# A change to a kernel

A Trainium2 kernel in raw Bass. Each change is traced through the code before it is run; then its result is given, and at the end why.

## The inputs

The reference program's inputs, by name, type and shape:

~~~text
L0_attn_x: float32 [1, 8192, 512]
L0_attn_Wq: float32 [512, 512]
L0_attn_Wk: float32 [512, 512]
L0_attn_Wv: float32 [512, 512]
L0_attn_Wf1: float32 [512, 32]
L0_attn_Wf2: float32 [32, 512]
L0_attn_Wg: float32 [512, 16]
L0_attn_Wo1: float32 [512, 32]
L0_attn_Wo2: float32 [32, 512]
L0_attn_ln_w: float32 [512]
L0_attn_Wout: float32 [512, 512]
L0_ffn_kernel: bfloat16 [512, 512]
L0_ffn_input_scale: float32 [1]
L0_ffn_kernel_scale: float32 [1]
L0_ffn_bias: bfloat16 [512]
~~~

## The kernel

This version passes the check below. Parts that the changes do not touch are left out, as marked.

~~~python
import concourse.bass as bass
from concourse import mybir
from contextlib import ExitStack
F32 = mybir.dt.float32
BF16 = mybir.dt.bfloat16
U32 = mybir.dt.uint32
ALU = mybir.AluOpType
ACT = mybir.ActivationFunctionType
P = 128
T = 8192
D = 512
KD = D // P
HD = 32
H = D // HD
NG = D // P
HG = H // NG
CH = 16
SUB = CH // 2
MI = 2 * CH
NCH = T // CH
BT = 512
QT = 2048
NQ = T // QT
UN = QT // CH
PT = 256
PU = PT // CH
NP = QT // PT
RC = 8
# ... lines 29 to 32 left out
NSRC = 5
RGAM = HD * RC
RQ0 = RGAM + RC
RAQ = RQ0 + CH * RC
RW = RAQ + CH * RC
# ... lines 38 to 43 left out
        self.sem, self.per = sem, per
    def at(self, n, c):
        return n * self.per + c
class Chain:
    def __init__(self, eng, sem, n, per):
        self.eng, self.sem, self.n, self.per, self.c = eng, sem, n, per, 0
    def tick(self, ins):
        self.c += 1
        ins.then_inc(self.sem, 1)
        return self.c
    def wait(self, c=None):
        self.eng.wait_ge(self.sem, self.n * self.per + (self.c if c is None else c) + 1)
    def link(self, ins):
        self.tick(ins)
        self.wait()
    def end(self):
        assert self.c == self.per, (self.c, self.per)
# ... lines 61 to 75 left out
def program(nc, x_d, Wq_d, Wk_d, Wv_d, Wf1_d, Wf2_d, Wg_d, Wo1_d, Wo2_d, lnw_d, Wout_d,
# ... lines 77 to 79 left out
    scratch = {m: nc.dram_tensor(f"{m}_scr", shape, F32).ap() for m, shape in dict(
        src=(NQ * NG, P, NSRC, QT),
        rec=(NQ * NG, P, UN // RC, RW),
        lv=(NQ * NG, P, NP, 2 * PU * MI),
        uw=(NQ * NG, P, UN // RC, 2 * HD * RC),
# ... lines 85 to 93 left out
        for has_q, q0, q1 in ((False, 0, 2), (True, 2, NQ)):
# ... lines 95 to 99 left out
def make_constants(nc, top):
    ident = top.enter_context(nc.sbuf_tensor("ident", [P, P], F32))
# ... lines 102 to 126 left out
def project(nc, sems, ctx, consts, scratch, x_r, out_r, Wq_d, Wk_d, Wv_d, Wf1_d, Wf2_d, Wg_d,
            kern_d, sin_d, sk_d, bias_d, has_q, q0, q1):
    tag = "pq" if has_q else "p"
    def sb(name, shape, dt=F32):
        return ctx.enter_context(nc.sbuf_tensor(f"{tag}_{name}", shape, dt))
    def sem(name):
        return sems.new(nc, f"{tag}_{name}")
    NT = BT // P
    NB = QT // BT
# ... lines 136 to 161 left out
    psD = [ctx.enter_context(nc.psum_tensor(f"{tag}_psD{i}", [P, 512], F32)) for i in range(4)]
# ... lines 163 to 166 left out
    x_in = [sem(f"x_in{b}") for b in range(2)]
# ... lines 168 to 201 left out
    passed_sp, passed_dve, passed_pool = (sem(f"passed_{e}") for e in ("sp", "dve", "pool"))
    sems.prime(nc)
    with nc.Block() as block:
# ... lines 205 to 229 left out
        def _(sp):
# ... lines 231 to 238 left out
            with sp.Fori(0, turns) as i:
                for s in range(NB):
# ... lines 241 to 244 left out
                    sp.dma_start(x[:, s % 2, :, :],
                                 x_r[bass.ds(row, BT), :].rearrange("(j p) d -> p j d", p=P)).then_inc(x_in[s % 2], 16)
# ... lines 247 to 249 left out
            for sm in (stored_y, stored_k, stored_a, stored_v, stored_lf) + ((stored_q,) if has_q else ()):
                sp.wait_ge(sm, 16 * turns * NB + 1)
        @block.gpsimd
        def _(pool):
            pool.sem_inc(yo_ready.sem, NT)
            with pool.Fori(0, turns) as i:
                for s in range(NB):
# ... lines 257 to 266 left out
                    pool.tensor_scalar(vq[:], xb[:], rsc[:, 0:1], None, ALU.mult).then_inc(v_scaled.sem, 1)
# ... lines 268 to 271 left out
                    pool.tensor_tensor(k2[:], kr[:], kr[:], ALU.mult).then_inc(k_sq.sem, 1)
# ... lines 273 to 275 left out
                    pool.tensor_tensor(kn[:], kr[:], kss[:], ALU.mult).then_inc(kn_ready.sem, 1)
                    pool.wait_ge(stored_y, n * 16 + 1)
                    for j in range(NT):
                        pool.wait_ge(yb_ready.sem, yb_ready.at(n, j + 1) + 1)
                        ch.link(pool.tensor_tensor(yb[:, j], yb[:, j], bias[:], ALU.add))
                        pool.tensor_tensor(yo[:, j], yb[:, j], x[:, b, j], ALU.add).then_inc(yo_ready.sem, 1)
                    ch.end()
        @block.scalar
        def _(act):
            act.sem_inc(act_free.sem, 3)
            act.wait_ge(setup, 1 + 1)
            with act.Fori(0, turns) as i:
                for s in range(NB):
# ... lines 289 to 305 left out
                    act.sem_inc(xnT_ready.sem, 1)
# ... lines 307 to 314 left out
                    act.sem_inc(silu_k.sem, 1)
# ... lines 316 to 319 left out
                    act.sem_inc(silu_v.sem, 1)
                    if has_q:
# ... lines 322 to 325 left out
                        act.sem_inc(silu_q.sem, 1)
# ... lines 327 to 340 left out
                    for j in range(NT):
# ... lines 342 to 346 left out
                        act.sem_inc(yb_ready.sem, 1)
# ... lines 348 to 350 left out
        def _(dve):
            ns = [0]
            def slink(ins):
                ns[0] += 1
                ins.then_inc(kern_steps, 1)
                dve.wait_ge(kern_steps, ns[0] + 1)
            dve.sem_inc(dve_free.sem, 3)
# ... lines 358 to 362 left out
            dve.sem_inc(setup, 1)
# ... lines 364 to 369 left out
            dve.sem_inc(kern_ready, 1)
            with dve.Fori(0, turns) as i:
                for s in range(NB):
# ... lines 373 to 380 left out
                    dve.wait_ge(x_in[b], (i * (NB // 2) + s // 2) * 16 + 16 + 1)
# ... lines 382 to 390 left out
                    dve.sem_inc(var_ready.sem, 1)
# ... lines 392 to 397 left out
                    for j in range(NT):
                        dve.tensor_scalar(xn[:, j, :], x[:, b, j, :], mv[:, j, 0:1], rs[:, j:j + 1],
                                          ALU.subtract, ALU.mult).then_inc(xn_ready.sem, 1)
# ... lines 401 to 403 left out
                    dve.tensor_scalar(cq[:], cq[:], FP8_MIN, FP8_MAGIC, ALU.max, ALU.mult).then_inc(cq_ready.sem, 1)
# ... lines 405 to 408 left out
                    dve.sem_inc(z_ready.sem, 1)
# ... lines 410 to 419 left out
                    dve.sem_inc(kss_ready.sem, 1)
                    dve.wait_ge(kn_ready.sem, kn_ready.at(n, 1) + 1)
                    dve.wait_ge(stored_a, n * 16 + 1)
                    for g in range(NG):
                        dve.tensor_tensor(av[:, g, :], bank()[:], kn[:, g, :], ALU.mult).then_inc(dve_free.sem, 1)
                    dve.wait_ge(dve_free.sem, dve_free.at(n, 12 + 3) + 1)
                    dve.sem_inc(a_ready.sem, 1)
                    ch.end()
        @block.tensor
        def _(pe):
            pe.wait_ge(loaded, NLOAD * 16 + 1)
            pe.wait_ge(kern_ready, 1 + 1)
            with pe.Fori(0, turns) as i:
                for s in range(NB):
# ... lines 434 to 445 left out
                    for kd in range(KD):
                        ps = bank_a()
                        for j in range(NT):
                            last = nc.tensor.transpose(ps[:, j * P:(j + 1) * P], xn[:, j, kd * P:(kd + 1) * P], ident[:])
                        last.then_inc(act_psum.sem, 1)
                    pe.wait_ge(xnT_ready.sem, xnT_ready.at(n, 1) + 1)
                    def product(ps, w, rows):
                        for kd in range(KD):
                            last = nc.tensor.matmul(ps[0:rows, :], w(kd), xnT[:, b, kd, :],
# ... lines 455 to 461 left out
                    for g in range(NG):
                        ps = bank_d()
# ... lines 464 to 466 left out
                    for g in range(NG):
                        ps = bank_d()
# ... lines 469 to 471 left out
                    for g in range(NG):
                        ps = bank_d()
# ... lines 474 to 476 left out
                    for j in range(NT):
                        ps = bank_a()
                        for kd in range(KD):
                            last = nc.tensor.matmul(ps[:], xq[:, kd, j * P:(j + 1) * P], kq[:, kd, :],
                                                    start=(kd == 0), stop=(kd == KD - 1))
                        last.then_inc(act_psum.sem, 1)
                    assert ja[0] == JA and jd[0] == JD
NSC = 2.0 ** 20
NBIAS = 10.0 * 0.6931471805599453
def chunks(nc, sems, ctx, consts, scratch):
    def sb(name, shape, dt=F32):
        return ctx.enter_context(nc.sbuf_tensor(f"c_{name}", shape, dt))
    def sem(name):
        return sems.new(nc, f"c_{name}")
    ident = consts["ident"]
# ... lines 492 to 498 stand in the diff
    dm, he = sb("dm", [P, 2, W]), sb("he", [P, 2, W])
    en, ff = sb("en", [P, PT, 2]), sb("ff", [P, PT, 2])
    LQ = MI + CH
    LQS = LQ + CH + SUB
    NMOV = 96
    lqx = sb("lqx", [P, 2, (PU + 1) * LQS])
    lqv = lqx[:].rearrange("p b (u x) -> p b u x", x=LQS)[:, :, 0:PU]
    lq, lq8 = lqv[:, :, :, 0:LQ], lqv[:, :, :, LQ:LQS]
    rr = sb("rr", [P, 2, MI, 2, PU])
    l0, re = sb("l0", [P, PU, MI]), sb("re", [P, PU, MI])
# ... lines 509 to 515 stand in the diff
    cst = sb("cstk", [P, UN, CH])
    ttr = sb("ttr", [P, NP, MI, PU])
    tl = sb("tl", [P, MI, HG, MI])
    lmask = sb("lmask", [P, CH, CH])
    wsb = sb("wsb", [P, 2, PU, HD])
    uwsb = sb("uwsb", [P, 2, RG, 2 * HD * RC])
    qmask, cmask = sb("qmask", [P, CH]), sb("cmask", [P, SUB])
    HD_DVE = 2
    tmpd = sb("tmpd", [P, HD_DVE, CH * (CH - 1)])
    tmpg = sb("tmpg", [P, HG - HD_DVE, CH * (CH - 1)])
    def ps(name, banks):
        return ctx.enter_context(nc.psum_tensor(f"c_{name}", [P, banks * 512], F32))
    psD, psC = ([ps(f"{m}{i}", n) for i in range(2)] for m, n in (("psD", 2), ("psC", 1)))
    psL = psC
    psW = ps("psW", 2)
    dslot = [t[:].rearrange("p (a x) -> p a x", a=RG)[:, :, 0:RC * LQ].rearrange("p a (r x) -> p a r x", r=RC) for t in psD]
    cslot = [t[:, 0:PU * (CH + SUB)].rearrange("p (u x) -> p u x", u=PU) for t in psC]
    wslot = psW[:].rearrange("p (u x) -> p u x", x=2 * HD)
    ITEMS = NQ * NG
# ... lines 535 to 542 stand in the diff
    rows_l, rows_ready, tm_ready = sem("left_rows_ready"), sem("rows_ready"), sem("row_major_ready")
    prods = sem("products_full")
    prods_free = sem("products_free")
    aq_free = sem("q_products_read")
    lanes, lanes_free = sem("lane_banks_full"), sem("lane_banks_free")
    mats, solved, tt_ready = sem("matrices_ready"), sem("solved"), sem("inverse_ready")
    uw, uw_free = sem("uw_full"), sem("uw_read")
    wt_ready = sem("w_transposed")
    setup, pool_setup = sem("setup"), sem("pool_setup")
    front_steps, back_steps, q_steps = sem("dve_front_steps"), sem("dve_back_steps"), sem("dve_q_steps")
    dve_solve, pool_solve = sem("dve_solve_steps"), sem("pool_solve_steps")
# ... lines 554 to 559 stand in the diff
        for i in range(2):
            body(i, False, True, i > 0, False)
        return [(2, NOQ, False), (NOQ, ITEMS, True)]
    def run(eng, body):
        for a, b, has_q in turns(body):
            with eng.Fori(a, b) as i:
# ... lines 566 to 577 stand in the diff
            t = tmp[:, 0:nh, 0:below * left].rearrange("p h (b l) -> p h b l", l=left)
# ... lines 579 to 597 stand in the diff
                settle(sp, passed_sp)
                sp.wait_ge(prods, j + 1 + 1)
                settle(sp, passed_sp)
                for h in range(HG):
                    r = slice(h * HD, (h + 1) * HD)
                    sp.dma_start(bda[r, p % 2, h], rr[r, p % 2]).then_inc(bdr_in[p % 2], 16)
            def out_right(i, p, has_q):
                j = i * NP + p
                sp.wait_ge(tm_ready, j + 1 + 1)
                settle(sp, passed_sp)
                sp.dma_start(scratch["lv"][bass.ds(i, 1), :, p, :].rearrange("a p x -> p (a x)"),
                             lv[:, p % 2].rearrange("p u m d -> p (u m d)")).then_inc(store1[p % 2], 16)
                if has_q:
                    sp.wait_ge(aq_free, (i - NOQ) * NP + p + 2 + 1)
                    settle(sp, passed_sp)
                rw = RW if has_q else RQ0
                sp.dma_start(scratch["rec"][bass.ds(i, 1), :, p * RG:(p + 1) * RG, 0:rw].rearrange("a p u c -> p (a u) c"),
                             rec[:, p % 2, :, 0:rw]).then_inc(store1[p % 2], 16)
            def bd_left(c, p):
                j = c * NP + p
                sp.wait_ge(uw, 2 * j + 1)
                settle(sp, passed_sp)
# ... lines 620 to 626 stand in the diff
                settle(sp, passed_sp)
                sp.dma_start(scratch["uw"][bass.ds(c, 1), :, p * RG:(p + 1) * RG, :].rearrange("a p u c -> p (a u) c"),
                             uwsb[:, p % 2]).then_inc(store2[p % 2], 16)
            def body(i, has_q, make, solve, out):
                if make:
# ... lines 632 to 656 stand in the diff
                sp.wait_ge(store1[b], ITEMS * (NP // 2) * 32 + 1)
                sp.wait_ge(store2[b], ITEMS * (NP // 2) * 16 + 1)
        @block.gpsimd
        def _(pool):
            n = [0]
            def link(ins):
# ... lines 663 to 669 stand in the diff
            link(pool.memset(keep[:, :, 0:1], 0.0))
            link(pool.affine_select(out=tl[:], in_=tl[:], compare_op=ALU.not_equal, fill=1.0, base=0,
                                    pattern=[[1, MI], [0, HG], [-1, MI]], channel_multiplier=0))
            link(pool.affine_select(out=lmask[:], in_=lmask[:], compare_op=ALU.is_gt, fill=0.0, base=0,
                                    pattern=[[1, CH], [-1, CH]], channel_multiplier=0))
            for h in range(HG):
                r = slice(h * HD, (h + 1) * HD)
                link(pool.affine_select(out=qmask[r], in_=qmask[r], compare_op=ALU.is_ge, fill=0.0, base=1,
                                        pattern=[[2, CH]], channel_multiplier=-1))
                link(pool.affine_select(out=qmask[r, SUB:CH], in_=qmask[r, SUB:CH], compare_op=ALU.is_ge, fill=0.0,
                                        base=-CH, pattern=[[0, SUB]], channel_multiplier=1))
                link(pool.affine_select(out=cmask[r], in_=cmask[r], compare_op=ALU.is_ge, fill=0.0,
                                        base=CH - 1, pattern=[[0, SUB]], channel_multiplier=-1))
# ... lines 683 to 710 stand in the diff
                        act.wait_ge(rows_ready, j + 1)
                        act.activation(en[:].rearrange("p t m -> p (t m)"), dm[:, b], ACT.Exp, scale=-1.0)
# ... lines 713 to 721 stand in the diff
                    for k in range(NB_BACK):
                        act.wait_ge(lanes, i * NL - NB_BACK + k + 1 + 1)
                        act.activation(ttr[:, :, 4 * k:4 * k + 4, :].rearrange("p a s u -> p s a u"),
                                       psL[k % 2][:].rearrange("p (s a u) -> p s a u", s=4, u=PU), ACT.Copy).then_inc(lanes_free, 1)
                    act.wait_ge(lanes_free, i * NL + 1 + 1)
                    act.sem_inc(tt_ready, 1)
                if make:
                    act.wait_ge(lanes_free, i * NL + NB_IN + 1 + 1)
                    for k in range(NB_X):
                        act.wait_ge(lanes, i * NL + NB_IN + k + 1 + 1)
                        s0 = CH + 4 * k
                        act.activation(tl[:, s0:s0 + 4, :, 0:CH],
                                       psL[k % 2][:].rearrange("p (s h r) -> p s h r", s=4, h=HG)[:, :, :, 0:CH], ACT.Copy)\
                           .then_inc(lanes_free, 1)
                    act.wait_ge(lanes_free, i * NL + NB_IN + NB_X + 1 + 1)
                    act.sem_inc(mats, 1)
            act.wait_ge(setup, 2 + 1)
            run(act, body)
# ... lines 740 to 746 stand in the diff
                j = i * NP + p
                b = p % 2
# ... lines 749 to 757 stand in the diff
                gmn = gm[:, b].rearrange("p (n s) m -> p n (s m)", s=SUB)
                mid = g8v[:, :, SUB // 2 - 1:SUB // 2].to_broadcast([P, NS, 2 * SUB])
                end = g8v[:, :, SUB - 1:SUB].to_broadcast([P, NS, 2 * SUB])
                ch.tick(dve.tensor_tensor(dm[:, b].rearrange("p (n s) -> p n s", n=NS), gmn, mid, ALU.subtract))
                ch.link(dve.tensor_tensor(he[:, b].rearrange("p (n s) -> p n s", n=NS), end, gmn, ALU.subtract))
                dve.sem_inc(gm_ready, 1)
                ch.end()
            def grouped(t):
                return t.rearrange("p (a r) t -> p a r t", r=RC)
            def back(i, p, has_q):
                j = i * NP + p
                b = p % 2
                ch = Chain(dve, back_steps, j, 3)
# ... lines 771 to 778 stand in the diff
                    return t.rearrange("p u (s m) -> p u s m", m=2)
                def v3t(t):
                    return t.rearrange("p (s m) u -> p u s m", m=2)
                def full(t):
                    return t.rearrange("p (u s) m -> p u s m", u=PU)
                rd, r8 = rr[:, b, :, 0, :], rr[:, b, 0:CH, 1, :]
                dve.tensor_tensor(v3t(rd), full(kk), full(en[:]), ALU.mult)
                dve.tensor_tensor(v3t(r8), half(kk, 0), half(hh, 0), ALU.mult)
                dve.tensor_tensor(v3(lq[:, b, :, 0:MI]), full(aa), full(ep), ALU.mult)
# ... lines 788 to 794 stand in the diff
                ch.link(dve.tensor_tensor(v3(lq8[:, b, :, 0:CH]), half(aa, 1), half(ff[:], 1), ALU.mult))
                dve.sem_inc(rows_l, 1)
                dve.tensor_tensor(v3(l0[:, :, 0:CH]), half(aa, 0), half(ff[:], 0), ALU.mult)
                dve.tensor_tensor(l0[:, :, CH:MI], lq8[:, b, :, 0:CH], gfirst.to_broadcast([P, PU, CH]), ALU.mult)
                dve.tensor_tensor(v3(re[:, :, CH:MI]), half(kk, 1), half(hh, 1), ALU.mult)
                ch.link(dve.tensor_tensor(re[:, :, 0:CH], r8.rearrange("p m u -> p u m"), gsec.to_broadcast([P, PU, CH]), ALU.mult))
                dve.wait_ge(store1[b], pair(i, p) * 32 + 1)
                if has_q:
                    q0v = rec[:, b, :, RQ0:RAQ].rearrange("p a (t r) -> p a r t", r=RC)
                    dve.tensor_tensor(q0v[:, :, :, 0:SUB], grouped(qv[:, :, 0:SUB]), grouped(ffq[:, :, 0:SUB]), ALU.mult)
                    dve.tensor_tensor(q0v[:, :, :, SUB:CH], grouped(lq8[:, b, :, CH:CH + SUB]),
                                      grouped(gfirst.to_broadcast([P, PU, SUB])), ALU.mult)
                dve.tensor_tensor(rec[:, b, :, RGAM:RQ0].unsqueeze(3), grouped(gfirst), grouped(gsec), ALU.mult)
                dve.wait_ge(vm_ready, j + 1 + 1)
                dve.transpose(lv[:, b, :, 0, :], l0[:])
                dve.transpose(lv[:, b, :, 1, :], vm[:].rearrange("p (u t) m -> p u (t m)", u=PU))
                for a in range(RG):
                    last = dve.transpose(rec[:, b, a, 0:RGAM].rearrange("p (c r) -> p r c", r=RC), re[:, a * RC:(a + 1) * RC, :])
                ch.link(last)
# ... lines 814 to 820 stand in the diff
                for a in range(RG):
                    last = dve.transpose(uwsb[:, p % 2, a, HD * RC:].rearrange("p (m r) -> p r m", r=RC),
                                         wsb[:, p % 2, a * RC:(a + 1) * RC, :])
                last.then_inc(wt_ready, 1)
            def read_q(i, p):
                jq = (i - NOQ) * NP + p
                b = p % 2
                ch = Chain(dve, q_steps, jq, 1)
                dve.wait_ge(prods_free, i * NP + p + 2 + 1)
                pq, pc = dslot[b][:, :, :, MI:LQ], cslot[b][:, :, CH:CH + SUB]
                aqv = rec[:, b, :, RAQ:RW].rearrange("p a (t r) -> p a r t", r=RC)
                settle(dve, passed_dve)
                ch.link(dve.copy_predicated(out=aqv, data=pq, mask=grouped(
                    qmask[:].bitcast(U32).unsqueeze(1).to_broadcast([P, PU, CH]))))
                settle(dve, passed_dve)
                dve.copy_predicated(out=aqv[:, :, :, SUB:CH], data=grouped(pc), mask=grouped(
                    cmask[:].bitcast(U32).unsqueeze(1).to_broadcast([P, PU, SUB]))).then_inc(aq_free, 1)
                ch.end()
# ... lines 839 to 862 stand in the diff
                    s0 = 4 * k
                    r0 = 0 if s0 < CH else CH
                    bank = psL[k % 2][:].rearrange("p (s h r) -> p s h r", s=4, h=HG)
                    settle(dve, passed_dve)
                    for h in range(HG):
                        last = dve.copy_predicated(out=tl[:, s0:s0 + 4, h, r0:r0 + CH], data=bank[:, :, h, r0:r0 + CH],
                                                   mask=lmask[:, s0 - r0:s0 - r0 + 4, :].bitcast(U32))
                    last.then_inc(lanes_free, 1)
            run(dve, body)
        @block.tensor
        def _(pe):
# ... lines 874 to 908 stand in the diff
                        for s in range(4):
                            last = nc.tensor.transpose(psL[k % 2][:, s * P:(s + 1) * P], buf(4 * k + s), ident[:])
                        last.then_inc(lanes, 1)
                if make:
                    pe.wait_ge(prods_free, (i + 1) * NP + 1 + 1)
                    if has_q:
                        pe.wait_ge(aq_free, (i + 1 - NOQ) * NP + 1 + 1)
                if solve:
                    pe.wait_ge(solved, 2 * i + 1)
# ... lines 918 to 923 left out
def chain_states(nc, sems, ctx, scratch):
    def sb(name, shape, dt=F32):
        return ctx.enter_context(nc.sbuf_tensor(f"s_{name}", shape, dt))
    def sem(name):
        return sems.new(nc, f"s_{name}")
# ... lines 929 to 931 left out
    bda = sb("bda", [P, 2, NG, HG, CH * RC])
    u = sb("u", [P, 2, NG, RC, HD])
    gam = sb("gam", [P, 2, NG, RC])
    NF, SPARE = NG // 2, 2
    NMOV = (1 + SPARE) * HD
    S = sb("S", [P, 2, 2, NF + SPARE, HD])
    X = sb("X", [P, 2, 2, NF + SPARE, HD])
# ... lines 939 to 941 left out
    psO = [ctx.enter_context(nc.psum_tensor(f"s_psO{i}", [P, 512], F32)) for i in range(2)]
# ... lines 943 to 951 left out
    LQ = 2 * HG * 16
# ... lines 953 to 979 left out
    passed_sp, passed_dve, passed_pool = (sem(f"passed_{e}") for e in ("sp", "dve", "pool"))
    sems.prime(nc)
    with nc.Block() as block:
        @block.gpsimd
        def _(pool):
# ... lines 985 to 987 left out
            def body(q, g0, n2, no2, par, out):
                n = n2 * 2 + par
                pool.wait_ge(in_m[par], n2 * LM + LM + 1)
                for c in range(RC):
                    m = n * RC + c
                    for f, gs in enumerate(halves):
                        pool.wait_ge(s_done[f], m + 1 + 1)
                        pool.tensor_tensor(GS[:, gs], S[:, c % 2, f, 0:NF], gam[:, par, gs, c:c + 1].to_broadcast([P, NG // 2, HD]),
                                           ALU.mult).then_inc(g_done[f], 1)
            groups(pool, body)
        @block.sync
        def _(sp):
            sp.wait_ge(zeroed, 6 + 1)
            def body(q, g0, n2, no2, par, out):
# ... lines 1002 to 1007 left out
                for h in range(HG):
                    r = slice(h * HD, (h + 1) * HD)
                    sp.dma_start(bdw[r, par, :, h], scratch["uw"][gs, r, ug, HD * RC:].rearrange("g p u c -> p g (u c)")).then_inc(in_m[par], 16)
                    sp.dma_start(bdr[r, par, :, h], scratch["rec"][gs, r, ug, 0:RGAM].rearrange("g p u c -> p g (u c)")).then_inc(in_m[par], 16)
                sp.dma_start(u[:, par].rearrange("p g r c -> p g (r c)"), scratch["uw"][gs, :, ug, 0:HD * RC].rearrange("g p u c -> p g (u c)")).then_inc(in_m[par], 16)
                sp.dma_start(gam[:, par], scratch["rec"][gs, :, ug, RGAM:RQ0].rearrange("g p u c -> p g (u c)")).then_inc(in_m[par], 16)
                if out:
                    for h in range(HG):
                        r = slice(h * HD, (h + 1) * HD)
                        sp.dma_start(bdq[r, par, :, h], scratch["rec"][gs, r, ug, RQ0:RAQ].rearrange("g p u c -> p g (u c)")).then_inc(in_q[par], 16)
                        sp.dma_start(bda[r, par, :, h], scratch["rec"][gs, r, ug, RAQ:RW].rearrange("g p u c -> p g (u c)")).then_inc(in_q[par], 16)
            groups(sp, body)
        @block.scalar
        def _(act):
            act.sem_inc(o_read, 1)
            def body(q, g0, n2, no2, par, out):
# ... lines 1024 to 1028 left out
                for c in range(RC):
                    act.wait_ge(o_full, no * RC + c + 1 + 1)
                    act.activation(osb[:, par, c, :], psO[c % 2][0:HG * CH, 0:NG * HD], ACT.Copy).then_inc(o_read, 1)
# ... lines 1032 to 1041 left out
        def _(dve):
            dve.wait_ge(zeroed, 6 + 1)
            dve.sem_inc(used, 1)
            for f in range(2):
                dve.sem_inc(s_done[f], 1)
            def body(q, g0, n2, no2, par, out):
                n, no = n2 * 2 + par, no2 * 2 + par
                dve.wait_ge(in_m[par], n2 * LM + LM + 1)
                for c in range(RC):
# ... lines 1051 to 1054 left out
                    for f, gs in enumerate(halves):
                        dve.wait_ge(x_full[f], m + 1 + 1)
                        dve.tensor_tensor(X[:, a, f, 0:NF], u[:, par, gs, c, :],
                                          psX[f][:, 0:P // 2].rearrange("p (g v) -> p g v", v=HD), ALU.add).then_inc(x_done[f], 1)
                    for f, gs in enumerate(halves):
                        dve.wait_ge(g_done[f], m + 1 + 1)
                        dve.wait_ge(s_full[f], m + 1 + 1)
                        dve.tensor_tensor(S[:, b, f, 0:NF], GS[:, gs],
                                          psS[f][:, 0:P // 2].rearrange("p (g v) -> p g v", v=HD), ALU.add).then_inc(s_done[f], 1)
# ... lines 1064 to 1067 left out
                dve.sem_inc(used, 1)
            groups(dve, body)
        @block.tensor
        def _(pe):
            pe.wait_ge(zeroed, 6 + 1)
            def body(q, g0, n2, no2, par, out):
                n, no = n2 * 2 + par, no2 * 2 + par
                pe.wait_ge(in_m[par], n2 * LM + LM + 1)
                if out:
                    pe.wait_ge(in_q[par], no2 * LQ + LQ + 1)
                for c in range(RC):
                    m = n * RC + c
                    a = c % 2
                    for ps, w, rhs, ready, done in ((psX, bdw, S, s_done, x_full), (psS, bdr, X, x_done, s_full)):
                        for f in range(2):
                            pe.wait_ge(ready[f], m + 1 + 1)
                            for k in range(NG // 2):
                                g = f * NG // 2 + k
                                last = nc.tensor.matmul(ps[f][:, k * HD:k * HD + NMOV], chunk(w[:, par, g], c), streamed(rhs, a, g),
                                                        start=True, stop=True)
                            last.then_inc(done[f], 1)
                    if out:
                        pe.wait_ge(o_read, no * RC + c + 1)
                        for g in range(NG):
                            ps = psO[c % 2][0:HG * CH, g * HD:g * HD + NMOV]
                            nc.tensor.matmul(ps, chunk(bdq[:, par, g], c), streamed(S, a, g), start=True, stop=False)
                            last = nc.tensor.matmul(ps, chunk(bda[:, par, g], c), streamed(X, a, g), start=False, stop=True)
                        last.then_inc(o_full, 1)
            groups(pe, body)
def finish(nc, sems, ctx, consts, scratch, x_r, out_r, Wo1_d, Wo2_d, lnw_d, Wout_d):
    def sb(name, shape, dt=F32):
        return ctx.enter_context(nc.sbuf_tensor(f"f_{name}", shape, dt))
    def sem(name):
        return sems.new(nc, f"f_{name}")
# ... lines 1102 to 1109 left out
    psT, psG1, psG, psY, psO = (ctx.enter_context(nc.psum_tensor(f"f_ps{m}", [P, 512], F32))
# ... lines 1111 to 1125 left out
    passed_sp, passed_dve, passed_pool = (sem(f"passed_{e}") for e in ("sp", "dve", "pool"))
    sems.prime(nc)
    with nc.Block() as block:
        @block.sync
        def _(sp):
# ... lines 1131 to 1133 left out
            for h in range(HG):
                sp.dma_start(wo2[:, h * P:(h + 1) * P].rearrange("r (g v) -> r g v", g=NG),
                             Wo2_d.rearrange("r (g h v) -> r h g v", g=NG, h=HG)[:, h]).then_inc(loaded, 16)
                sp.dma_start(lnw[:, h * P:(h + 1) * P].rearrange("p (g v) -> p g v", g=NG),
                             lnw_d.rearrange("(a g h v) -> a h g v", a=1, g=NG, h=HG)[:, h].to_broadcast([P, NG, HD])).then_inc(loaded, 16)
            def body(n2, i0, par, rows):
# ... lines 1140 to 1142 left out
                sp.dma_start(o[0:rows, par].rearrange("p (h x) -> p h x", h=HG),
                             scratch["o"][:, bass.ds(i0 + OUT0, rows), :].rearrange("h t x -> t h x")).then_inc(rows_in[par], 16)
# ... lines 1145 to 1149 left out
        def _(act):
# ... lines 1151 to 1155 left out
            def body(n2, i0, par, rows):
# ... lines 1157 to 1159 left out
                act.activation(xnT[:, :, 0:rows], psT[:].rearrange("p (k t) -> p k t", k=KD)[:, :, 0:rows], ACT.Copy).then_inc(xT_r, 1)
# ... lines 1161 to 1204 left out
        def _(pe):
            pe.wait_ge(loaded, (1 + NG + 2 * HG) * 16 + 1)
            def body(n2, i0, par, rows):
                n = n2 * 2 + par
                pe.wait_ge(xn_r, n + 1 + 1)
                for kd in range(KD):
                    last = nc.tensor.transpose(psT[:, kd * P:kd * P + rows], xn[0:rows, kd * P:(kd + 1) * P], ident[0:rows, 0:rows])
                last.then_inc(xT_f, 1)
                pe.wait_ge(xT_r, n + 1 + 1)
                for kd in range(KD):
                    last = nc.tensor.matmul(psG1[0:HD, 0:rows], wo1[:, kd, :], xnT[:, kd, 0:rows], start=(kd == 0), stop=(kd == KD - 1))
# ... lines 1216 to 1219 left out
                for kd in range(KD):
                    last = nc.tensor.transpose(psY[:, kd * P:kd * P + rows], yn[0:rows, kd * P:(kd + 1) * P], ident[0:rows, 0:rows])
                last.then_inc(yT_f, 1)
                pe.wait_ge(yT_r, n + 1 + 1)
                for kd in range(KD):
                    last = nc.tensor.matmul(psO[0:rows], ynT[:, kd, 0:rows], wout[:, kd, :], start=(kd == 0), stop=(kd == KD - 1))
# ... lines 1226 to 1245 left out
~~~

## The check

Each version is built for the chip and then run in the instruction-level simulator with its race detector on. The run must end, and the outputs must be finite and agree with the reference within bounds. A version can fail by a data race, a semaphore race, a deadlock, NaN or inf, wrong values, a read of memory that it has not written, or a refusal by the build. The simulator fills memory that was never written with NaN and refuses most reads of bytes that still belong to an earlier tile. The race detector takes semaphore waits and drains, with what follows from them, as order. Queue order serves between TensorE's matmuls and transposes, except in the row-tile case below; on another engine it does not order a compute instruction's write after an earlier compute instruction's read, whatever the distance. It also counts as data races, when nothing orders them, two engines on one PSUM bank and 32-partition quadrant, reads included; two matmuls from different row tiles of one tiling mode into one bank and quadrant; and two Pool instructions in which different Q7 cores both read or both write the same 16 partitions, the cores being counted from each operand's start partition. A wait on an engine's compute instruction covers its earlier compute instructions. Most reads of SBUF or PSUM bytes last written under another tensor's name are refused, padding included.

## Change 1, to the kernel above

~~~diff
--- before.py
+++ after.py
@@ -492,7 +492,8 @@
     RG = PU // RC
     NS = PT // SUB
     W = PU * MI
-    src = sb("src", [P, 2, NSRC, PT])
+    NB = 3
+    src = sb("src", [P, NB, NSRC, PT])
     keep = sb("keep", [P, NS, SUB])
     g8 = sb("g8", [P, PT])
     gm = sb("gm", [P, 2, PT, 2])
@@ -509,7 +510,7 @@
     vm = sb("vm", [P, PT, 2])
     rec = sb("rec", [P, 2, RG, RW])
     lv = sb("lv", [P, 2, PU, 2, HD])
-    lvc = sb("lvc", [P, 2, PU, 2 * HD])
+    lvc = sb("lvc", [P, 2, PU * 2 * HD])
     bda = sb("bda", [P, 2, HG, MI, 2, PU])
     bdt = sb("bdt", [P, 2, HG, MI, PU])
     dst = sb("dstk", [P, UN, MI])
@@ -535,8 +536,9 @@
     NOQ = (OT0 // QT) * NG
     NB_BACK, NB_IN, NB_X = 8, 8, 4
     NL = NB_BACK + NB_IN + NB_X
-    x_in, bdr_in, bdt_in, store1, store2 = ([sem(f"{m}{b}") for b in range(2)] for m in
-                                            ("pieces_in", "bd_right_in", "bd_left_in", "stored_right", "stored_uw"))
+    bdr_in, bdt_in, store1, store2 = ([sem(f"{m}{b}") for b in range(2)] for m in
+                                      ("bd_right_in", "bd_left_in", "stored_right", "stored_uw"))
+    x_in = [sem(f"pieces_in{b}") for b in range(NB)]
     src_free = sem("pieces_used")
     gm_ready, vm_ready = sem("gm_ready"), sem("vm_ready")
     exps = sem("exps_ready")
@@ -554,6 +556,7 @@
     passed_sp, passed_dve = sem("passed_sp"), sem("passed_dve")
     sems.prime(nc)
     SOLVE_STEPS = 2 * (MI - 2)
+    ROUNDS = [1 + (MI - 2) * p // NP for p in range(NP + 1)]
     def pair(i, p):
         return i * (NP // 2) + p // 2
     def turns(body):
@@ -566,12 +569,15 @@
                 body(i, has_q, True, True, True)
         body(ITEMS, True, False, True, True)
         body(ITEMS + 1, True, False, False, True)
-    def solve_item(eng, c, steps, tmp, h0, h1, between=None):
-        ch = Chain(eng, steps, c, SOLVE_STEPS)
-        eng.wait_ge(mats, c + 2)
+    def loads(i, p):
+        b = p % NB
+        return i * len(range(b, NP, NB)) + p // NB + 1
+    def freed(i, p):
+        return i * NP + (p - NB + 1 if p >= NB else max(range(p, NP, NB)) - NP + 1)
+    def solve_rounds(eng, ch, tmp, h0, h1, first, last):
         nh = h1 - h0
         tlh = tl[:].rearrange("p s h r -> p h s r")
-        for r in range(1, MI - 1):
+        for r in range(first, last):
             below, left = MI - 1 - r, r
             col = tlh[:, h0:h1, r + 1:MI, r:r + 1].to_broadcast([P, nh, below, left])
             row = tlh[:, h0:h1, r:r + 1, 0:r].to_broadcast([P, nh, below, left])
@@ -579,19 +585,15 @@
             ch.link(eng.tensor_tensor(t, col, row, ALU.mult))
             acc = tlh[:, h0:h1, r + 1:MI, 0:r]
             ch.link(eng.tensor_tensor(acc, acc, t, ALU.add))
-            if between:
-                between(r)
-        eng.sem_inc(solved, 1)
-        ch.end()
     with nc.Block() as block:
         @block.sync
         def _(sp):
             def load(i, p, has_q):
-                sp.wait_ge(src_free, i * NP + p + 1)
+                sp.wait_ge(src_free, freed(i, p) + 2 + 1)
                 settle(sp, passed_sp)
                 ns = NSRC if has_q else NSRC - 1
-                sp.dma_start(src[:, p % 2, 0:ns, :], scratch["src"][bass.ds(i, 1), :, 0:ns, p * PT:(p + 1) * PT]
-                             .rearrange("a p m t -> p (a m) t")).then_inc(x_in[p % 2], 16)
+                sp.dma_start(src[:, p % NB, 0:ns, :], scratch["src"][bass.ds(i, 1), :, 0:ns, p * PT:(p + 1) * PT]
+                             .rearrange("a p m t -> p (a m) t")).then_inc(x_in[p % NB], 16)
             def bd_right(i, p):
                 j = i * NP + p
                 sp.wait_ge(rows_l, j + 1 + 1)
@@ -620,7 +622,7 @@
                 for h in range(HG):
                     r = slice(h * HD, (h + 1) * HD)
                     sp.dma_start(bdt[r, p % 2, h], ttr[r, p]).then_inc(bdt_in[p % 2], 16)
-                sp.dma_start(lvc[:, p % 2].rearrange("p u x -> p (u x)"), scratch["lv"][bass.ds(c, 1), :, p, :]
+                sp.dma_start(lvc[:, p % 2], scratch["lv"][bass.ds(c, 1), :, p, :]
                              .rearrange("a p x -> p (a x)")).then_inc(bdt_in[p % 2], 16)
             def out_left(c, p):
                 sp.wait_ge(wt_ready, c * NP + p + 1 + 1)
@@ -632,25 +634,28 @@
                     load(i, 0, has_q)
                     load(i, 1, has_q)
                 if out:
-                    c = i - 2
-                    sp.wait_ge(tt_ready, c + 1 + 1)
+                    sp.wait_ge(tt_ready, i - 2 + 1 + 1)
                     settle(sp, passed_sp)
                     for b in range(2):
-                        sp.wait_ge(store1[b], (c + 1) * (NP // 2 * 32) + 1)
+                        sp.wait_ge(store1[b], (i - 2 + 1) * (NP // 2 * 32) + 1)
                         settle(sp, passed_sp)
-                    for p in range(NP):
-                        bd_left(c, p)
-                        if p:
-                            out_left(c, p - 1)
-                    out_left(c, NP - 1)
-                if make:
-                    for p in range(NP):
-                        bd_right(i, p)
+                    bd_left(i - 2, 0)
+                for p in range(NP):
+                    if make:
                         if p + 2 < NP:
                             load(i, p + 2, has_q)
+                        bd_right(i, p)
                         if p:
                             out_right(i, p - 1, has_q)
+                    if out:
+                        if p + 1 < NP:
+                            bd_left(i - 2, p + 1)
+                        if p:
+                            out_left(i - 2, p - 1)
+                if make:
                     out_right(i, NP - 1, has_q)
+                if out:
+                    out_left(i - 2, NP - 1)
             sp.wait_ge(setup, 2 + 1)
             run(sp, body)
             for b in range(2):
@@ -663,7 +668,7 @@
                 n[0] += 1
                 ins.then_inc(pool_setup, 1)
                 pool.wait_ge(pool_setup, n[0] + 1)
-            for t in (bda, bdt, lqx, rr, gm, vm, tl, rec):
+            for t in (bda, bdt, lqx, lvc, rr, gm, vm, tl, rec):
                 link(pool.memset(t[:], 0.0))
             for t in (keep, lmask, qmask, cmask):
                 link(pool.memset(t[:], 1.0))
@@ -683,28 +688,31 @@
             pool.sem_inc(setup, 1)
             def body(i, has_q, make, solve, out):
                 if solve:
-                    solve_item(pool, i - 1, pool_solve, tmpg, HD_DVE, HG)
+                    ch = Chain(pool, pool_solve, i - 1, SOLVE_STEPS)
+                    pool.wait_ge(mats, i - 1 + 2)
+                    solve_rounds(pool, ch, tmpg, HD_DVE, HG, 1, MI - 1)
+                    pool.sem_inc(solved, 1)
+                    ch.end()
             run(pool, body)
         @block.scalar
         def _(act):
             def body(i, has_q, make, solve, out):
-                if out:
-                    for p in range(NP):
-                        j = (i - 2) * NP + p
-                        act.wait_ge(store2[p % 2], pair(i - 2, p) * 16 + 1)
-                        for c in range(2):
-                            act.wait_ge(uw, 2 * j + c + 3 + 1)
-                            us = slice(c * RC, (c + 1) * RC)
-                            act.activation(wsb[:, p % 2, us, :], wslot[:, us, 0:HD], ACT.Copy)
-                            act.activation(uwsb[:, p % 2, c, 0:HD * RC].rearrange("p (r v) -> p r v", r=RC),
-                                           wslot[:, us, HD:2 * HD], ACT.Copy).then_inc(uw_free, 1)
+                def read_uw(p):
+                    j = (i - 2) * NP + p
+                    act.wait_ge(store2[p % 2], pair(i - 2, p) * 16 + 1)
+                    for c in range(RG):
+                        act.wait_ge(uw, 2 * j + c + 3 + 1)
+                        us = slice(c * RC, (c + 1) * RC)
+                        act.activation(wsb[:, p % 2, us, :], wslot[:, us, 0:HD], ACT.Copy)
+                        act.activation(uwsb[:, p % 2, c, 0:HD * RC].rearrange("p (r v) -> p r v", r=RC),
+                                       wslot[:, us, HD:2 * HD], ACT.Copy).then_inc(uw_free, 1)
                 def read_products(p):
                     us = slice(p * PU, (p + 1) * PU)
                     act.wait_ge(prods, i * NP + p + 3 + 1)
                     act.activation(dst[:, us, :].rearrange("p (a r) m -> p a r m", r=RC), dslot[p % 2][:, :, :, 0:MI], ACT.Copy)
                     act.activation(cst[:, us, :], cslot[p % 2][:, :, 0:CH], ACT.Copy).then_inc(prods_free, 1)
-                if make:
-                    for p in range(NP):
+                for p in range(NP):
+                    if make:
                         j = i * NP + p
                         b = p % 2
                         act.wait_ge(gm_ready, j + 1 + 1)
@@ -713,9 +721,12 @@
                         act.activation(dm[:, b], dm[:, b], ACT.Exp)
                         act.activation(ff[:], gm[:, b], ACT.Exp)
                         act.activation(he[:, b], he[:, b], ACT.Exp).then_inc(exps, 1)
-                        act.activation(vm[:, :, 1], src[:, b, 2, :], ACT.Copy).then_inc(vm_ready, 1)
+                        act.activation(vm[:, :, 1], src[:, p % NB, 2, :], ACT.Copy).then_inc(vm_ready, 1)
                         if p:
                             read_products(p - 1)
+                    if out:
+                        read_uw(p)
+                if make:
                     read_products(NP - 1)
                 if solve:
                     act.wait_ge(uw, 2 * NP * (i - 1) + 2 + 1)
@@ -740,7 +751,7 @@
         @block.vector
         def _(dve):
             dve.wait_ge(setup, 1 + 1)
-            for s, credit in ((src_free, 1), (exps, 1), (prods, 2), (prods_free, 1), (lanes_free, 1), (aq_free, 1), (uw, 2), (uw_free, 1)):
+            for s, credit in ((src_free, 2), (exps, 1), (prods, 2), (prods_free, 1), (lanes_free, 1), (aq_free, 1), (uw, 2), (uw_free, 1)):
                 dve.sem_inc(s, credit)
             dve.sem_inc(setup, 1)
             def front(i, p):
@@ -749,9 +760,9 @@
                 ch = Chain(dve, front_steps, j, 5)
                 gmv = gm[:, b].rearrange("p (n s) m -> p n s m", s=SUB)
                 g8v = g8[:].rearrange("p (n s) -> p n s", s=SUB)
-                dve.wait_ge(x_in[b], (pair(i, p) + 1) * 16 + 1)
+                dve.wait_ge(x_in[p % NB], loads(i, p) * 16 + 1)
                 ch.link(dve.tensor_tensor_scan(out=g8[:], data0=keep[:].rearrange("p n s -> p (n s)"),
-                                               data1=src[:, b, 3, :], initial=0.0, op0=ALU.mult, op1=ALU.add))
+                                               data1=src[:, p % NB, 3, :], initial=0.0, op0=ALU.mult, op1=ALU.add))
                 dve.wait_ge(exps, j + 1)
                 ch.tick(dve.tensor_copy(gm[:, b, :, 1], g8[:]))
                 ch.link(dve.tensor_copy(gmv[:, :, 1:SUB, 0], g8v[:, :, 0:SUB - 1]))
@@ -771,8 +782,8 @@
                 dve.wait_ge(exps, j + 2 + 1)
                 dve.wait_ge(prods, j + 1 + 1)
                 ep, hh = (t[:, b].rearrange("p (t m) -> p t m", m=2) for t in (dm, he))
-                kk = src[:, b, 0, :].unsqueeze(2).to_broadcast([P, PT, 2])
-                aa = src[:, b, 1, :].unsqueeze(2).to_broadcast([P, PT, 2])
+                kk = src[:, p % NB, 0, :].unsqueeze(2).to_broadcast([P, PT, 2])
+                aa = src[:, p % NB, 1, :].unsqueeze(2).to_broadcast([P, PT, 2])
                 def half(t, c):
                     return t.rearrange("p (u c s) m -> p u c s m", u=PU, c=2)[:, :, c]
                 def v3(t):
@@ -788,7 +799,7 @@
                 gf = ff[:].rearrange("p (u t) m -> p u (t m)", u=PU)
                 gfirst, gsec = gf[:, :, CH - 1:CH], gf[:, :, MI - 1:MI]
                 if has_q:
-                    qv = src[:, b, 4, :].rearrange("p (u t) -> p u t", u=PU)
+                    qv = src[:, p % NB, 4, :].rearrange("p (u t) -> p u t", u=PU)
                     dve.tensor_tensor(lq[:, b, :, MI:MI + CH], qv, ep[:, :, 1].rearrange("p (u t) -> p u t", u=PU), ALU.mult)
                     ffq = ff[:, :, 1].rearrange("p (u t) -> p u t", u=PU)
                     dve.tensor_tensor(lq8[:, b, :, CH:CH + SUB], qv[:, :, SUB:CH], ffq[:, :, SUB:CH], ALU.mult)
@@ -814,7 +825,6 @@
                 for s in (tm_ready, rows_ready, src_free):
                     dve.sem_inc(s, 1)
                 ch.end()
-            W_FIRST, W_STEP = 7, 3
             def w_turned(c, p):
                 j = c * NP + p
                 dve.wait_ge(uw_free, 2 * j + 3 + 1)
@@ -839,24 +849,31 @@
             def body(i, has_q, make, solve, out):
                 if make:
                     front(i, 0)
+                ch = Chain(dve, dve_solve, i - 1, SOLVE_STEPS) if solve else None
+                if make:
+                    front(i, 0)
+                for p in range(NP):
+                    if make:
+                        if p + 1 < NP:
+                            front(i, p + 1)
+                        back(i, p, has_q)
+                    if solve:
+                        if p == 0:
+                            dve.wait_ge(mats, i - 1 + 2)
+                        solve_rounds(dve, ch, tmpd, 0, HD_DVE, ROUNDS[p], ROUNDS[p + 1])
+                    if p and make and has_q:
+                        read_q(i, p - 1)
+                    if p and out:
+                        w_turned(i - 2, p - 1)
                 if solve:
-                    solve_item(dve, i - 1, dve_solve, tmpd, 0, HD_DVE,
-                               (lambda r: w_turned(i - 2, (r - W_FIRST) // W_STEP)
-                                if r >= W_FIRST and (r - W_FIRST) % W_STEP == 0 and (r - W_FIRST) // W_STEP < NP
-                                else None) if out else None)
-                elif out:
-                    for p in range(NP):
-                        w_turned(i - 2, p)
+                    dve.sem_inc(solved, 1)
+                    ch.end()
+                if make and has_q:
+                    read_q(i, NP - 1)
+                if out:
+                    w_turned(i - 2, NP - 1)
                 if not make:
                     return
-                for p in range(NP):
-                    if p + 1 < NP:
-                        front(i, p + 1)
-                    back(i, p, has_q)
-                    if has_q and p:
-                        read_q(i, p - 1)
-                if has_q:
-                    read_q(i, NP - 1)
                 dve.wait_ge(lanes_free, i * NL + 1 + 1)
                 for k in range(NB_IN):
                     dve.wait_ge(lanes, i * NL + k + 1 + 1)
@@ -874,35 +891,41 @@
             def left(t):
                 return t.rearrange("p h m -> p (h m)")
             def body(i, has_q, make, solve, out):
+                def inverse_products(p):
+                    j = (i - 2) * NP + p
+                    b = p % 2
+                    pe.wait_ge(bdt_in[b], (pair(i - 2, p) + 1) * ((HG + 1) * 16) + 1)
+                    for c in range(RG):
+                        pe.wait_ge(uw_free, 2 * j + c + 1)
+                        for r in range(RC):
+                            u, x = c * RC + r, r * 2 * HD
+                            n = NMOV if r < RC - 1 else 2 * HD
+                            last = nc.tensor.matmul(psW[:, c * 512 + x:c * 512 + x + n], left(bdt[:, b, :, :, u]),
+                                                    lvc[:, b, u * 2 * HD:u * 2 * HD + n], start=True, stop=True)
+                        last.then_inc(uw, 1)
+                def products(p):
+                    j = i * NP + p
+                    b = p % 2
+                    pe.wait_ge(rows_l, j + 1 + 1)
+                    pe.wait_ge(bdr_in[b], (pair(i, p) + 1) * (HG * 16) + 1)
+                    pe.wait_ge(prods_free, j + 1)
+                    if has_q:
+                        pe.wait_ge(aq_free, (i - NOQ) * NP + p + 1)
+                    for u in range(PU):
+                        for ps, o, k, x in ((psD[b], u // RC * 512 + u % RC * LQ, 0, 0), (psC[b], u * (CH + SUB), 1, LQ)):
+                            o2 = u * LQS + x
+                            last = nc.tensor.matmul(ps[:, o:o + NMOV], left(bda[:, b, :, :, k, u]), lqx[:, b, o2:o2 + NMOV],
+                                                    start=True, stop=True)
+                    last.then_inc(prods, 1)
                 if out:
                     pe.wait_ge(tt_ready, i - 1 + 1)
-                    for p in range(NP):
-                        j = (i - 2) * NP + p
-                        b = p % 2
-                        pe.wait_ge(bdt_in[b], (pair(i - 2, p) + 1) * ((HG + 1) * 16) + 1)
-                        for c in range(RG):
-                            pe.wait_ge(uw_free, 2 * j + c + 1)
-                            for u in range(c * RC, (c + 1) * RC):
-                                last = nc.tensor.matmul(wslot[:, u, :], left(bdt[:, b, :, :, u]), lvc[:, b, u, :],
-                                                        start=True, stop=True)
-                            last.then_inc(uw, 1)
-                if make:
-                    if solve:
-                        pe.wait_ge(lanes_free, i * NL - NB_BACK + 1 + 1)
-                    for p in range(NP):
-                        j = i * NP + p
-                        b = p % 2
-                        pe.wait_ge(rows_l, j + 1 + 1)
-                        pe.wait_ge(bdr_in[b], (pair(i, p) + 1) * (HG * 16) + 1)
-                        pe.wait_ge(prods_free, j + 1)
-                        if has_q:
-                            pe.wait_ge(aq_free, (i - NOQ) * NP + p + 1)
-                        for u in range(PU):
-                            for ps, o, k, x in ((psD[b], u // RC * 512 + u % RC * LQ, 0, 0), (psC[b], u * (CH + SUB), 1, LQ)):
-                                o2 = u * LQS + x
-                                last = nc.tensor.matmul(ps[:, o:o + NMOV], left(bda[:, b, :, :, k, u]), lqx[:, b, o2:o2 + NMOV],
-                                                        start=True, stop=True)
-                        last.then_inc(prods, 1)
+                if make and solve:
+                    pe.wait_ge(lanes_free, i * NL - NB_BACK + 1 + 1)
+                for p in range(NP):
+                    if out:
+                        inverse_products(p)
+                    if make:
+                        products(p)
                 def lane_transposes(buf, ns, first):
                     for k in range(ns // 4):
                         pe.wait_ge(lanes_free, i * NL + first + k + 1)
~~~

### Trace

1. The hunks, in order.
- 492: `src` goes from 2 slots to `NB = 3`.
- 509: `lvc` is flattened to `[P, 2, PU * 2 * HD]`.
- 535: `x_in` becomes three semaphores.
- 554: `ROUNDS` splits the 30 solve rounds over NP = 8 pieces.
- 566, 579: `loads`, `freed` and `solve_rounds` are new; the `between` hook goes.
- 585, 620, 632: SP loads through `p % NB` and interleaves left and right pieces.
- 663: Pool also clears `lvc`.
- 683, 713: Pool calls `solve_rounds`; ACT interleaves `read_uw` with the exponentials.
- 740, 749, 771, 788: DVE credits `src_free` by 2 and reads `src` at `p % NB`.
- 814, 839: `W_FIRST, W_STEP` go; DVE `body` is rewritten around `front`, `back`, solve rounds, `read_q`, `w_turned`.
- 874: PE gets `inverse_products` (NMOV = 96 columns) and `products`, interleaved.

2. Space. `src` grows by 5*256*4 = 5120 B.
Bytes per partition: src 15360, keep 1024, g8 1024, gm 4096, dm and he 8192, en and ff 4096, lqx 2*17*72*4 = 9792, rr 8192, l0 and re 4096, vm 2048, rec 2*2*520*4 = 8320, lv 8192, lvc 8192.
Then bda 32768, bdt 16384, dst 16384, cst 8192, ttr 16384, tl 16384, lmask 1024, wsb 4096, uwsb 8192, masks 96, tmpd and tmpg 3840.
The sum is 206368, and 206880 with `ident`. The Trainium skill's SBUF page leaves about 208 KiB usable, so about 6,000 B remain. The other constants are left out, so the total cannot be closed, but the printed lines show no overflow.

3. Does a third `src` slot get overwritten early? `freed(i, 3)` = 8i+1, so SP waits for 8i+4; with prime 1 and credit 2 that needs 8i+1 backs, i.e. piece 0 done. For p = 0, `max(range(0, 8, 3))` = 6 gives 8i-1, so seven pieces of item i-1, piece 6 included. For p = 1 it is 8i, after piece 7; for p = 2 it is 8i-2, after piece 5. At i = 0, p = 2 the wait is for 1, which prime meets. All right.
`loads`: slots 0 and 1 get three loads an item, slot 2 gets two. Item 0, p = 7: slot 1, 0+2+1 = 3. Matches the increments of 16.

4. Does `inverse_products` leave its bank or its operand? For r = 6, x = 384 and n = 96, so it ends at 480. For r = 7, x = 448 and n = 64, so it ends at 512. The operand for u = 15 ends at 15*64+64 = 1024, the row's end. The spare 32 columns are overwritten by the next matmul, also `start=True`, in TensorE order. `lvc` is filled by the DMA counted in `bdt_in`. Closed.

5. Rounds: `ROUNDS` = 1, 4, 8, 12, 16, 19, 23, 27, 31. That is 30 rounds, two links each, 60 = `SOLVE_STEPS`. The chain is opened once on DVE, so `ch.end()` holds. The `solved` increment remains one per engine.

6. Can the interleaving lock? `back(p)` waits for `prods` j+2 with 3 at start, so products of piece p-1 minus one credit, already issued by PE before. `bd_left(c, p+1)` needs `uw` 2(j+1)+1 against a start of 3, which is 2j inverse groups, done through piece p-1. `w_turned(p-1)` needs `read_uw(p-1)`, which ACT reaches before stage p. No cycle appears among these.

7. DVE `body`. The unchanged lines `if make:` / `front(i, 0)` stand at the top. The added lines then give `ch = Chain(...)` and again `if make:` / `front(i, 0)`. Is the kept call removed anywhere? The hunk header says 31 new lines, and counting both calls gives 31. So `front(i, 0)` is emitted twice for each item. Both have j = 8i and `Chain(dve, front_steps, j, 5)`.

8. Trip i = 0, first call, j = 0. `front_steps` starts at 1 after priming. Five ticks take it to 6; the last `ch.link` waits for 0+5+1 = 6. `dve.sem_inc(gm_ready, 1)` takes it to 2. `ch.end()` passes, as `c` is a Python count.

9. Trip i = 0, second call. `x_in[0]` ≥ 17 is already met. The scan writes `g8` and its link waits for `front_steps` ≥ 2, but the value is already 6. The wait does not cover this scan. `exps` ≥ 1 is met too. Then `tensor_copy(gm[:, b, :, 1], g8[:])` reads `g8` with nothing ordering it after the second scan. The Trainium skill's Vector page says that the DRAIN does not make a same-engine read-after-write safe, so a semaphore is needed; this one is stale.

10. Does anything hold ACT off? After the first `gm_ready`, ACT's `act.wait_ge(gm_ready, j + 1 + 1)` = 2 passes. It reads `gm[:, 0]`, reads `dm[:, 0]` into `en`, and writes `dm[:, 0]` in `act.activation(dm[:, b], dm[:, b], ACT.Exp)`, likewise `he`. The second `front` writes `gm[:, 0]`, `dm[:, 0]` and `he[:, 0]`, and waits only for `exps` ≥ 1, which is the state before ACT's exponentials. So DVE writes and ACT reads and writes on the same SBUF bytes are unordered.

11. Does it heal later? `front_steps` is 11 after the second call, while `front(0, 1)` waits for 7 to 11. Those are met beforehand, so each later scan also lacks its link. `gm_ready` runs one ahead, so at piece 0 of the next item ACT's wait for 10 is met by the calls for item 0, and ACT may read `gm[:, 0]` before it is written. This only adds faults. None of these counts falls short, so no hang arises first.

12. Is it a semaphore race instead? After priming, all `front_steps` increments come from DVE, and the second call's waits are met by the first call's settled increments. The fault met first is in the accesses to `g8`, `gm`, `dm` and `he`. Wrong values or NaN would need the run to get further than the detector allows.

13. Weighing: the doubled `front(i, 0)` is present on every schedule in the first item, before any product is formed. The slot arithmetic, `lvc` windows and solve split close. The forecast is a data race on DVE's second front for piece 0.

Verdict before the run: it fails with a data race (chance of passing: 3 in 100).

### Result

The version failed with a data race.

~~~text
RaceCondition: Single-core race (core 0)
READ(c_g8) without proper synchronization with prior op WRITE(c_g8) which is DVE instruction #552, but this READ is only synchronized with DVE instructions through #551.
Prior Instruction I-8535 : DVE TensorScalarPtr wait:S[c_pieces_in0]>=17 out=[dt.float32@c_g8_set:[[256, 128], [1, 256]]] in=[dt.float32@c_keep_set:[[256, 128], [1, 256]], 0, dt.float32@c_src_set+768:[[3840, 128], [1, 256]]] op0=AluOpType.mult reverse0=False op1=AluOpType.add reverse1=False apply_transpose=False is_tensor_scalar_addr=False is_scalar_tensor_tensor=True is_tensor_tensor_scan=True negate_second_output=False  update:S[c_dve_front_steps]++1
Current Instruction I-8538 : DVE TensorCopy wait:S[c_exps_ready]>=1 out=[dt.float32@c_gm_set+1:[[1024, 128], [2, 256]]] in=[dt.float32@c_g8_set:[[256, 128], [1, 256]]]  update:S[c_dve_front_steps]++1
~~~

## Trying a fix

Steps 7 and 9 found it. I-8535, DVE #552, is the second call's scan, with its `c_pieces_in0` wait of 17; I-8538 is the copy reading `c_g8`. A repair must leave one `front(i, 0)` per item; dropping the added call restores the five-step count.

~~~diff
--- before.py
+++ after.py
@@ -851,6 +851,4 @@
                     front(i, 0)
                 ch = Chain(dve, dve_solve, i - 1, SOLVE_STEPS) if solve else None
-                if make:
-                    front(i, 0)
                 for p in range(NP):
                     if make:
~~~

Each piece then runs `front` once, so `front_steps` gains 5 and `gm_ready` 1 per piece, and each link covers its own scan again. The three-slot waits, 60 solve steps and interleaved `bd_left`, `read_uw` and `w_turned` orders were recounted without finding a cycle. What remains is a fault that the early race hid: the space total or a left-out line such as `settle`. That risk is modest. Chance of passing: 87 in 100.

The patched version passed the check.

The run confirms the cause. With one `front(i, 0)` an item, the links cover their own scans again, and no fault that the race hid showed. The patched version was not run on a chip. The patch cures the fault and gives up no overlap and no part of the change. Dropping the other call, above `ch = Chain(...)`, would serve as well. The remark about `settle` rested on left-out lines. The space total could not be a fault that the race hid: the failing version had already been built when it ran, and the patch changes no allocation.

## Why change 1 failed

The deciding rule is the one that the check states, that order comes from semaphore waits and drains, together with the Trainium skill's Vector page: a same-engine read after write needs such an order, and the pipeline flush (DRAIN) that follows every Vector instruction by itself does not supply it. A wait for at least a count orders the new write only while the count cannot be reached without that write.

Before the change the first `front(i, 0)` stood alone, so each `link` had a count that its own instruction had to bring about.

A chip would likely be harmed too (not run). In the reported pair both scans write the same values, but `front(0, 1)` waits for 7, 9 and 11 with 11 already reached. `gm_ready` also runs one ahead, so ACT may read `gm[:, 0]` of the next item too early.

The trace in hindsight. Step 7 found the doubled call, and step 9 named the very pair in the message. Steps 7 to 9 decide the case, and they hold.

Recounted: 206368 and 206880 B, `ROUNDS`, the `freed` and `loads` values, the matmul ends at 480 and 512, and the 31 new lines all hold.

Step 2 rested partly on left-out constants; the build and the pass close that doubt for the simulator. The pass also bears out the conclusions of steps 3 to 6 there. The further faults of steps 10 and 11, on `dm`, `he`, `gm` and the early `gm_ready`, are not in the patched version, since they come from the second call. The message does not show them.

To carry over. When a loop body is rearranged around helpers whose waits are absolute counts, check that each helper is emitted exactly once per index, unchanged context lines included. A repeated call finds its waits already met, so its links no longer cover their own instructions, and the calls after it run with counts that are ahead.
